# A change to a kernel

A Trainium2 kernel in raw Bass. Each change is traced through the code before it is run; then its result is given, and at the end why.

## The inputs

From the reference program:

~~~python
kernel_name = 'mk_adaln_d1_jaxref_r4_8b40f5'
~~~

The reference program's inputs, by name, type and shape:

~~~text
L0_attn_x: float32 [4, 1024, 256]
L0_attn_Wq: float32 [256, 256]
L0_attn_bq: float32 [256]
L0_attn_Wk: float32 [256, 256]
L0_attn_bk: float32 [256]
L0_attn_Wv: float32 [256, 256]
L0_attn_bv: float32 [256]
L0_ffn_gate_w: float32 [256, 8]
L0_ffn_dense_1_w: float32 [8, 1024, 256]
L0_ffn_dense_1_b: float32 [8, 1024]
L0_ffn_dense_2_w: float32 [8, 256, 512]
L0_ffn_dense_2_b: float32 [8, 256]
L0_c: float32 [4, 256]
L0_wmod: float32 [256, 1536]
~~~

## The kernel

This version passes the check below. Parts that the changes do not touch are left out, as marked.

~~~python
import math
from contextlib import ExitStack
import numpy as np
import concourse.bass as bass
from concourse import mybir
ALU = mybir.AluOpType
ACT = mybir.ActivationFunctionType
F32 = mybir.dt.float32
BF16 = mybir.dt.bfloat16
FP16 = mybir.dt.float16
I32 = mybir.dt.int32
U32 = mybir.dt.uint32
AX_X = mybir.AxisListType.X
P = 128
BATCH, SEQ, D = 4, 1024, 256
TOKENS = BATCH * SEQ
KD = D // P
EXPERTS, HID = 8, 512
KF = HID // P
TOP_K = 2
BLK = 512
NBLK = TOKENS // BLK
TPB = BLK // P
TILES = TOKENS // P
PAIRS = TOKENS * TOP_K
PCOLS = PAIRS // P
SUB = 2
MT = SUB * P
BIG = PAIRS // MT
SMALL = EXPERTS - 1
MOE_TILES = BIG + SMALL
SLOT_COLS = SUB * BIG + SMALL
ROW = 2 * D + 4
OUT_ROWS = TOKENS + SUB * P
EPS_UNIT, EPS_LN = 1e-8, 1e-5
ALPHA, LIMIT = 1.702, 9.0
KEY, VAL, QRY = 0, 1, 2
SX, SW, SH = 8.0, 64.0, 16.0
SUP = SX * SW
GLU_TOP = LIMIT / (1.0 + math.exp(-ALPHA * LIMIT))
XG = 6
# ... lines 42 to 59 stand in the diff
    items = []
    for t in range(-1, NBLK + 2):
        if t + 1 < NBLK:
            items += [("z", t + 1, i) for i in range(6)]
        if t == -1:
# ... lines 65 to 85 left out
def adaln_moe_kernel(nc, x, wqkv, bqkv, gate_w, w1, b1, w2, b2, c_t, wmod, dft, idft, ident, tri, iota, ramp, out):
# ... lines 87 to 95 left out
    with ExitStack() as ctx:
        def sb(name, shape, dt=F32):
            return ctx.enter_context(nc.sbuf_tensor(name, shape, dt))
        def sem(name):
            return ctx.enter_context(nc.semaphore(name))
# ... lines 101 to 113 left out
        iota_sb = iota_all[:, 0:P]
        pcol = iota_all[:, P:P + 1]
# ... lines 116 to 119 left out
        def carve(n):
            cursor[0] += n
            assert cursor[0] <= REGION, cursor
            return region[:, cursor[0] - n:cursor[0]]
# ... lines 124 to 127 left out
        NB = BLK + TPB
# ... lines 129 to 145 left out
        NF = 2 * P + 1
# ... lines 147 to 175 left out
        w2_sb = carve(EXPERTS * KF * D).bitcast(FP16).rearrange("p (a n) -> p a n", a=2)
        xg_raw = carve(XG * SUB * ROW)
        xg = xg_raw.bitcast(FP16).rearrange("p (s u d) -> p s u d", s=XG, u=SUB)
        xg_rows = xg_raw.bitcast(I32).rearrange("p (s u d) -> p s u d", s=XG, u=SUB)
        xg_t = carve(2 * SUB * D).bitcast(FP16).rearrange("p (s c n) -> p s c n", s=2, c=2 * KD)
        gs = carve(SUB * HID).rearrange("p (f n) -> p f n", f=KF)
        vv = carve(2 * SUB * HID).rearrange("p (s f n) -> p s f n", s=2, f=KF)
        hid = carve(2 * SUB * HID).bitcast(FP16).rearrange("p (s a f n) -> p s a f n", s=2, a=2, f=KF)
        cursor[0] = max(cursor[0], extra_at + 2 * WCH)
        b1_t = carve(EXPERTS * 2 * KF).rearrange("p (e a q) -> p e a q", e=EXPERTS, a=2)
# ... lines 186 to 191 stand in the diff
        pw_now = carve(2 * SUB).rearrange("p (s u) -> p s u", s=2)
        te_cmp = carve(SLOT_COLS * EXPERTS).rearrange("p (i e) -> p i e", e=EXPERTS)
        col_e = carve(SLOT_COLS)
        perm = carve(3 * SLOT_COLS).rearrange("p (a i) -> p a i", a=3)
        tile_e = carve(TE)
        words = carve(SIX + 1)
        spare = carve(SUB)
# ... lines 199 to 202 left out
        hi_hot = carve(SLOT_COLS * PCOLS // 2).bitcast(FP16).rearrange("p (i c) -> p i c", c=PCOLS)
        hi_val = carve(SLOT_COLS * PCOLS // 2).bitcast(FP16).rearrange("p (i c) -> p i c", c=PCOLS)
        PARTS = 4
        PC = PCOLS // PARTS
        in_part = carve(PCOLS // 2).bitcast(FP16)
        part_at = carve(PARTS)
        placed = carve(PARTS * SLOT_COLS).rearrange("p (q i) -> p q i", q=PARTS)
        placed_k = carve(PARTS * SLOT_COLS).rearrange("p (q i) -> p q i", q=PARTS)
        cursor[0] = EXPERTS * KF * D + 12 * TPB
        lo_hot = carve(P * PCOLS // 2).bitcast(FP16).rearrange("p (i c) -> p i c", c=PCOLS)
        ramp_sb = carve((P + 1) * PCOLS // 2).bitcast(FP16)
# ... lines 214 to 231 left out
        odd_e, room = carve(SMALL), carve(1)
# ... lines 233 to 237 left out
        ps = ctx.enter_context(nc.psum_tensor("ps", [P, 8, 512], F32))
        TP, OUT, ROT0 = 0, 2, 4
# ... lines 240 to 259 left out
        (route, w_exp, perm_mm, tiles_ready, w_sub, top_max, top_idx, ramp_in, early_ready, base_ready, late_ready,
         late_mm, rank_mm, lo_made, hi_made, row_made, first_tp, first_x) = (
            sem(n) for n in ("route w_exp perm_mm tiles_ready w_sub top_max top_idx ramp_in early_ready base_ready "
# ... lines 263 to 271 left out
        gathered = sems("gathered", XG)
# ... lines 273 to 291 left out
        LAST = NBLK - 1
# ... lines 293 to 298 left out
        def load_weights(sp, n):
# ... lines 300 to 305 left out
            at = (n if n < W1_CHUNKS else W2_ORDER[n - W1_CHUNKS]) * WCH
            src = (w1 if n < W1_CHUNKS else w2)[:, at:at + WCH]
            sp.dma_start(staged(n), src).then_inc(w_in[stage_of(n)], 16)
        def parts_of(n):
            if n < W1_CHUNKS:
                return [w1_sb[:, a, n * WCH:(n + 1) * WCH] for a in (HI, LO)]
            at = W2_ORDER[n - W1_CHUNKS] * WCH
            return [w2_sb[:, a, at:at + WCH] for a in (HI, LO)]
        @block.sync
        def _(sp):
# ... lines 316 to 324 left out
            sp.dma_start(mod_tab, mod_rows.bitcast(I32)).then_inc(mod_out, 16)
            sp.wait_ge(mod_out, 16)
            sp.dma_start(mod_bc.bitcast(I32), mod_tab[:, 0:3, :].partition_broadcast(P)).then_inc(mod_in, 16)
            sp.dma_start(gb_bc[:].bitcast(I32), mod_tab[0:2, 3, :].partition_broadcast(P)).then_inc(gb_in, 16)
            for n in range(2, 6):
                load_weights(sp, n)
            for t in range(LAST):
                sp.wait_ge(x2_sum, 16 * (t + 1))
                sp.dma_start(out_blk[t], x2).then_inc(x2_out, 16)
                if t == 2:
                    sp.wait_ge(gb_out, 16 * 2)
                    sp.dma_start(gb_bc[:].bitcast(I32), mod_tab[2:4, 3, :].partition_broadcast(P)).then_inc(gb_in, 16)
# ... lines 337 to 341 left out
                if t == BATCH + 1:
                    sp.dma_start(out[TOKENS:OUT_ROWS, :].rearrange("(u p) d -> p u d", p=P), gb_bc[:, 0:SUB, :]).then_inc(spare_out, 16)
# ... lines 344 to 369 left out
            for t in range(2, MOE_TILES):
                sp.wait_ge(gathered[t % XG], moved(t, XG))
# ... lines 372 to 378 left out
        def _(pe):
            def transform_weights():
                pe.wait_ge(wraw_in, 32)
                for c in range(3):
                    for kd in range(KD):
                        for ke in range(KD):
                            mm = pe.matmul(ps[:, c * KD + kd, 0:NF], wraw[:, c, ke, kd * P:(kd + 1) * P],
                                           dft_sb[:, ke, :], start=(ke == 0), stop=(ke == KD - 1))
                        mm.then_inc(pe_setup, 1)
                scale_columns()
                pe.wait_ge(bq_in, 32)
                for r in range(3):
                    for ke in range(KD):
                        lhs = dft_sb[:, ke, r * P:(r + 1) * P] if r < 2 else alt_rep
                        mm = pe.matmul(ps[:, 6, 3 * r:3 * r + 3], lhs, bq_sb[:, ke, :],
                                       start=(ke == 0), stop=(ke == KD - 1))
                mm.then_inc(pe_setup, 1)
            def scale_columns():
                pe.wait_ge(sca_in, 16)
                pe.wait_ge(silu_done, 1)
                for w in range(2):
                    for kd in range(KD):
                        for ke in range(KD):
                            at = w * D + kd * P
                            mm = pe.matmul(ps[:, 7, (w * KD + kd) * BATCH:(w * KD + kd + 1) * BATCH],
                                           wmod_sb[:, ke, at:at + P], c_silu[:, ke, :],
                                           start=(ke == 0), stop=(ke == KD - 1))
                mm.then_inc(sca_mm, 1)
            def modulation_rows():
                pe.wait_ge(wmod_in, 16)
                for half in range(2):
                    for ke in range(KD):
                        mm = pe.matmul(ps[0:BATCH, OUT + half, :], c_silu[:, ke, :],
                                       wmod_sb[:, ke, (2 + 2 * half) * D:(4 + 2 * half) * D],
                                       start=(ke == 0), stop=(ke == KD - 1))
                    mm.then_inc(mod_mm, 1)
            def transpose_rows(src, t, done):
                for k in range(KD):
                    for j in range(TPB):
                        mm = pe.transpose(ps[:, TP + k, j * P:(j + 1) * P], src[:, j, k * P:(k + 1) * P],
                                          ident_sb[:])
                    mm.then_inc(done, 1)
# ... lines 421 to 431 left out
            def transform(t):
                for i in range(6):
                    c, r = i // 2, i % 2
                    bank_free(pe, ("z", t, i))
                    for k in range(KD):
                        if i == 0:
                            pe.wait_ge(ht_ready, KD * t + k + 1)
                        mm = pe.matmul(rot(("z", t, i)), w_spec[:, c, k, r * P:(r + 1) * P], h_t[:, k, :],
                                       start=(k == 0), stop=(k == KD - 1))
                    mm.then_inc(z_mm, 1)
            def nyquist_cols(t):
# ... lines 443 to 447 left out
                for j in range(TPB):
                    for k in range(KD):
                        mm = pe.matmul(rot(("ny", t, 0))[:, 3 * j:3 * j + 3], h_t[:, k, j * P:(j + 1) * P],
                                       w_spec[:, :, k, 2 * P], start=False, stop=(j == TPB - 1 and k == KD - 1))
                mm.then_inc(nymm, 1)
# ... lines 453 to 459 left out
            def gate_rows(t):
                pe.wait_ge(h2_lo, t + 1)
                pe.wait_ge(ht_ready, KD * min(t + 4, NBLK))
                for k in range(KD):
                    bank = ps[:, TP + k, :].bitcast(FP16)
                    for a in (HI, LO):
                        for j in range(TPB):
                            mm = pe.transpose(bank[:, a * BLK + j * P:a * BLK + (j + 1) * P],
                                              h2_parts[:, j, a, k * P:(k + 1) * P], ident_h[:])
                    mm.then_inc(tp2_done, 1)
            def gate(t):
                pe.wait_ge(h2t_ready, KD * (t + 1))
                bank_free(pe, ("gate", t, 0))
                for j in range(TPB):
                    n = 0
                    for k in range(KD):
                        cols = h_t[:, k, :].bitcast(FP16)
                        for xa, wa in SPLIT:
                            mm = pe.matmul(rot(("gate", t, 0))[:, j * EXPERTS:(j + 1) * EXPERTS],
# ... lines 479 to 481 left out
                mm.then_inc(gate_mm, 1)
            def low_piece(t, i):
                if t == 0:
                    pe.wait_ge(gate_split, 4)
                n, at = 2 * t + i // 2, (i % 2) * BLK
# ... lines 487 to 491 left out
            def low_weights(t):
                for i in range(4):
                    n, at = 2 * t + i // 2, (i % 2) * BLK
# ... lines 495 to 500 left out
            def nyquist_row(t):
                pe.wait_ge(ny_done, t + 1)
                bank_free(pe, ("row", t, 0))
                for j in range(TPB):
                    mm = pe.transpose(rot(("row", t, 0))[0:1, j * P:(j + 1) * P], ny_g[:, j:j + 1], ident_sb[:])
                mm.then_inc(row_mm, 1)
            def inverse(t):
# ... lines 508 to 511 left out
                for j in range(TPB):
# ... lines 513 to 522 left out
                    mm = pe.matmul(cols, prod[:, 0, IM, j * P:(j + 1) * P], idft_ga[:, IM, :], start=False, stop=True)
                    if t == LAST and j == 1:
                        mm.then_inc(l_idft, 1)
                mm.then_inc(idft_done, 1)
# ... lines 527 to 531 left out
            def rank_all():
# ... lines 533 to 535 left out
                for at, n, hot, before in ((0, C1, picked, ahead), (C1, C2, picked2, ahead2)):
# ... lines 537 to 539 left out
                    mm = pe.matmul(cols, tri_b[0:1, 1, :], base_b[0:1, :].unsqueeze(2).to_broadcast([1, EXPERTS, n]),
                                   start=False, stop=True)
                mm.then_inc(rank_mm, 1)
            def last_rows(h):
                pe.wait_ge(l_lo, h + 1)
                for k in range(KD):
                    bank = ps[:, TP + k, :].bitcast(FP16)
                    for a in (HI, LO):
                        for j in (2 * h, 2 * h + 1):
                            mm = pe.transpose(bank[:, a * BLK + j * P:a * BLK + (j + 1) * P],
                                              h2_parts[:, j, a, k * P:(k + 1) * P], ident_h[:])
                    mm.then_inc(l_tp, 1)
            def last_gate(h):
                pe.wait_ge(l_ht, KD * (h + 1))
                bank_free(pe, ("gate", LAST, 0))
                for j in (2 * h, 2 * h + 1):
                    n = 0
                    for k in range(KD):
                        cols = h_t[:, k, :].bitcast(FP16)
                        for xa, wa in SPLIT:
                            mm = pe.matmul(rot(("gate", LAST, 0))[:, j * EXPERTS:(j + 1) * EXPERTS],
# ... lines 561 to 563 left out
                mm.then_inc(l_gate, 1)
            def place_pairs():
                pe.wait_ge(l_x2, 2)
                for c in range(PCOLS):
                    q = c // PC
# ... lines 569 to 575 stand in the diff
            for t in range(-1, NBLK):
                if t == -1:
                    project(0)
                    transform(0)
                    nyquist_cols(0)
# ... lines 581 to 619 left out
            rank_totals()
            rank_all()
            low_weights(9)
            place_pairs()
            pe.wait_ge(w_lo[1], 2 * 10)
# ... lines 625 to 633 stand in the diff
                mm.then_inc(first_tp, 1)
            def up(t, s, e, landed, between=None, wide=MT):
                if landed is None:
                    pe.wait_ge(first_x, t + 1)
                else:
                    pe.wait_ge(xgt[s], landed)
                for half in range(2):
                    for a, freed, done in ((0, gs_ready, up_g), (1, v_ready, up_v)):
                        if not isinstance(t, int) or t >= 1:
                            pe.wait_ge(freed, 2 * t + half - 1)
                        for f in (2 * half, 2 * half + 1):
                            n = 0
                            for k in range(KD):
                                for wa in (HI, LO):
                                    w = w1_sb[:, wa, bass.ds(e * (KD * 2 * HID) + (k * 2 + a) * HID + f * P, P)]
                                    for xa in (HI, LO)[:2 - wa]:
                                        mm = pe.matmul(ps[:, GV + 2 * half + a, (f % 2) * MT:(f % 2) * MT + wide], w,
                                                       xg_t[:, s, xa * KD + k, 0:wide],
                                                       start=(n == 0), stop=(n == 3 * KD - 1))
                                        n += 1
                        mm.then_inc(done, 1)
                    if half == 0 and between is not None:
                        between()
            def down(t, s, e, used, parts=SUB):
                pe.wait_ge(hid_ready, t + 1)
                if used is not None:
                    pe.wait_ge(y_ready, used)
                for u in range(parts):
                    n = 0
                    for k in range(KF):
                        for wa in (HI, LO):
                            w = w2_sb[:, wa, bass.ds(e * (KF * D) + k * D, D)]
                            for xa in (HI, LO)[:2 - wa]:
                                mm = pe.matmul(ps[:, YB + s, u * D:(u + 1) * D], hid[:, s, xa, k, u * P:(u + 1) * P], w,
                                               start=(n == 0), stop=(n == 3 * KF - 1))
                                n += 1
                mm.then_inc(down_done, 1)
            def experts(n):
                word = pe.value_load(te_word[0:1, bass.ds(n, 1)], min_val=0, max_val=8 ** (XG + 1) - 1)
                return [word >> (3 * m) & 7 for m in range(XG + 1)]
            def six_turns(n, first=False):
# ... lines 675 to 688 stand in the diff
            with pe.Fori(1, ROUNDS) as n:
                six_turns(n)
            e = experts(ROUNDS)
            for t in range(XG * ROUNDS, MOE_TILES):
                if t + 1 < MOE_TILES:
                    up(t + 1, (t + 1) % 2, e[t % XG + 1], moved(t + 1, 2, 2), wide=P * subs(t + 1))
                down(t, t % 2, e[t % XG], rows_to(t - 1), parts=subs(t))
        @block.scalar
        def _(act):
            nc.scalar.dma_start(c_sb, c_t).then_inc(c_in, 16)
            nc.scalar.dma_start(dft_sb, dft[:, :, 0:NF]).then_inc(wraw_in, 16)
            nc.scalar.dma_start(ident_sb[:], ident).then_inc(ident_in, 16)
# ... lines 701 to 708 left out
            def weights_in():
                for n in range(6):
                    act.wait_ge(pe_setup, n + 1)
                    nc.scalar.activation(w_spec[:, n // KD, n % KD, :], ps[:, n, 0:NF], ACT.Copy).then_inc(act_setup, 1)
# ... lines 713 to 716 left out
                nc.scalar.activation(sca_t.rearrange("p w k b -> p (w k b)"), ps[:, 7, 0:4 * BATCH],
                                     ACT.Copy).then_inc(sca_copied, 1)
                act.wait_ge(pe_setup, 7)
                nc.scalar.activation(bias_f, ps[:, 6, 0:9], ACT.Copy).then_inc(act_setup, 1)
            def modulation_rows():
                for half in range(2):
                    act.wait_ge(mod_mm, half + 1)
                    nc.scalar.activation(mod_rows[:, 2 * half:2 * half + 2, :],
                                         ps[0:BATCH, OUT + half, :].rearrange("b (m d) -> b m d", m=2),
                                         ACT.Copy).then_inc(mod_copied, 1)
# ... lines 727 to 751 left out
            def evacuate(t):
# ... lines 753 to 779 left out
                nc.scalar.activation(z[:, t % 2, :, RE, BLK:NB], cols, ACT.Copy).then_inc(ny_out, 1)
# ... lines 781 to 787 left out
            def gate_rows(t):
                for k in range(KD):
# ... lines 790 to 792 left out
                    nc.scalar.activation(h_t[:, k, :].bitcast(FP16), ps[:, TP + k, :].bitcast(FP16),
                                         ACT.Copy).then_inc(h2t_ready, 1)
            def gate(t):
                act.wait_ge(gate_mm, t + 1)
                nc.scalar.activation(gates[:, t * TPB:(t + 1) * TPB, :],
                                     rot(("gate", t, 0))[:, 0:TPB * EXPERTS].rearrange("p (j e) -> p j e", j=TPB),
                                     ACT.Copy, scale=1.0 / (SX * SW)).then_inc(gate_ready, 1)
            def residual(t):
# ... lines 801 to 803 left out
                nc.scalar.activation(x2, ps[:, OUT:OUT + 2, :].rearrange("p a (j d) -> p (a j) d", d=D),
                                     ACT.Copy).then_inc(x2_ready, 1)
            def split_rows(t):
# ... lines 807 to 812 left out
                nc.scalar.activation(h2_parts[:, :, HI, :], x2, ACT.Copy).then_inc(h2_hi, 1)
            def split_weights(n):
# ... lines 815 to 819 left out
                nc.scalar.activation(parts_of(n)[HI], staged(n), ACT.Copy, scale=SW).then_inc(w_hi, 1)
            def low_piece(t, i):
# ... lines 822 to 824 left out
                nc.scalar.activation(parts_of(2 * t + i // 2)[LO][:, (i % 2) * BLK:(i % 2 + 1) * BLK],
                                     rot(("lo", t, i)), ACT.Copy).then_inc(w_lo[i // 2], 1)
            def low_weights(t):
                act.wait_ge(g_ready, 2 * NBLK)
                for i in range(4):
                    act.wait_ge(lo_mm, 4 * t + i + 1)
                    nc.scalar.activation(parts_of(2 * t + i // 2)[LO][:, (i % 2) * BLK:(i % 2 + 1) * BLK],
                                         ps[:, TP + i % 2, :], ACT.Copy).then_inc(w_lo[i // 2], 1)
            def last_residual(h):
                act.wait_ge(l_idft if h == 0 else idft_done, 1 if h == 0 else NBLK)
                act.wait_ge(nymm, NBLK)
                nc.scalar.activation(x_last[:, 2 * h:2 * h + 2, :],
                                     ps[:, OUT + h, :].rearrange("p (j d) -> p j d", d=D), ACT.Copy).then_inc(l_x2, 1)
# ... lines 838 to 841 left out
            def last_split(h):
# ... lines 843 to 845 left out
                nc.scalar.activation(h2_parts[:, 2 * h:2 * h + 2, HI, :], x2[:, 2 * h:2 * h + 2, :],
                                     ACT.Copy).then_inc(l_hi, 1)
            def last_rows(h):
                for k in range(KD):
                    act.wait_ge(l_tp, KD * h + k + 1)
                    both = [v.bitcast(FP16).rearrange("p (a n) -> p a n", a=2)[:, :, h * 2 * P:(h + 1) * 2 * P]
                            for v in (h_t[:, k, :], ps[:, TP + k, :])]
                    nc.scalar.activation(both[0], both[1], ACT.Copy).then_inc(l_ht, 1)
            def last_gate(h):
                act.wait_ge(l_gate, h + 1)
                at = LAST * TPB + 2 * h
                cols = rot(("gate", LAST, 0))[:, 2 * h * EXPERTS:(2 * h + 2) * EXPERTS]
                nc.scalar.activation(gates[:, at:at + 2, :], cols.rearrange("p (j e) -> p j e", j=2),
# ... lines 859 to 866 stand in the diff
                nc.scalar.activation(prod[0:1, 0, IM, 0:BLK], rot(("row", t, 0))[0:1, :], ACT.Copy).then_inc(row_ready, 1)
            weights_in()
            project(1)
            spectra(0)
# ... lines 871 to 943 left out
            def gate_half(t, e, between=None, wide=MT):
                for half in range(2):
                    act.wait_ge(up_g, 2 * t + half + 1)
                    if half == 0 and (not isinstance(t, int) or t >= 1):
                        act.wait_ge(h_ready, t)
                    for f in range(2):
                        ins = nc.scalar.activation(gs[:, 2 * half + f, 0:wide], ps[:, 4 + 2 * half, f * MT:f * MT + wide],
                                                   ACT.Gelu_apprx_sigmoid, scale=1.0 / SUP,
                                                   bias=b1_t[:, bass.ds(e, 1), 0, 2 * half + f])
                    ins.then_inc(gs_ready, 1)
                    if half == 0 and between is not None:
                        between()
            def high(t, s, wide=MT):
                act.wait_ge(h_ready, t + 1)
                if not isinstance(t, int) or t >= 2:
                    act.wait_ge(down_done, t - 1)
                nc.scalar.activation(hid[:, s, HI, :, 0:wide], vv[:, s, :, 0:wide], ACT.Copy,
                                     scale=SH / SUP).then_inc(hid_hi, 1)
            def experts(n):
                word = act.value_load(te_word[0:1, bass.ds(n, 1)], min_val=0, max_val=8 ** (XG + 1) - 1)
                return [word >> (3 * m) & 7 for m in range(XG + 1)]
# ... lines 965 to 979 stand in the diff
            e = experts(ROUNDS)
            for t in range(XG * ROUNDS, MOE_TILES - 1):
                gate_half(t + 1, e[t % XG + 1], wide=P * subs(t + 1))
                high(t + 1, (t + 1) % 2, wide=P * subs(t + 1))
        @block.vector
        def _(dve):
            V = nc.vector
            V.memset(eps_col, EPS_LN)
            V.memset(ny_run[:, 0:1], 0.0)
# ... lines 989 to 1008 left out
            def modulation():
# ... lines 1010 to 1012 left out
                V.tensor_scalar(mod_tmp, g, 0.0, 2.0, ALU.is_ge, ALU.mult).then_inc(mod_ready, 1)
# ... lines 1014 to 1042 left out
            def bind(t):
# ... lines 1044 to 1075 left out
                first = t % 2 == 0
                at, kv = t % 2 * TPB, prod[:, 0, RE, BLK:NB]
# ... lines 1078 to 1141 left out
            def done(*group):
                for ins in group:
                    ins.then_inc(route, 1)
                steps[0] += len(group)
                dve.wait_ge(route, steps[0])
# ... lines 1147 to 1211 left out
            for h in range(2):
                last_moments(h)
            for h in range(2):
                last_ln2(h)
            for h in range(2):
# ... lines 1217 to 1223 stand in the diff
            top2(LAST)
            dve.wait_ge(top_max, NBLK)
            V.tensor_tensor(pw_tmp[:, 0, :], best[:, :, 1], best[:, :, 0], ALU.subtract).then_inc(w_sub, 1)
            dve.wait_ge(top_idx, NBLK)
            picks(C1, PCOLS, picked2, keep2, ahead2).then_inc(late_ready, 1)
            count, pairs, odd, pairs_f, odd_f, upto, odds, first, before, lift_e, from_e, at_e = (
                small[:, i, :] for i in range(12))
            dve.wait_ge(late_mm, 1)
            done(V.tensor_scalar(count.bitcast(I32), rot(("row", LAST, 0))[:, 0:EXPERTS], float(P - 1), None, ALU.add))
            done(V.tensor_scalar(pairs.bitcast(I32), count.bitcast(I32), 8, 1, ALU.logical_shift_right,
                                 ALU.logical_shift_left),
                 V.tensor_scalar(odd.bitcast(I32), count.bitcast(I32), 7, 1, ALU.logical_shift_right, ALU.bitwise_and))
            done(V.tensor_copy(small[:, 3:5, :], small[:, 1:3, :].bitcast(I32)))
# ... lines 1237 to 1239 left out
            V.tensor_scalar(base_b, first, float(P), None, ALU.mult).then_inc(base_ready, 1)
            done(V.tensor_scalar(room, upto[:, EXPERTS - 1:EXPERTS], float(SUB * BIG), None, ALU.max))
            done(V.scalar_tensor_tensor(out=lift_e, in0=before, scalar=room, in1=upto, op0=ALU.add, op1=ALU.subtract))
            done(V.scalar_tensor_tensor(out=lift_e, in0=before, scalar=float(SMALL), in1=lift_e, op0=ALU.is_lt,
                                        op1=ALU.mult), V.tensor_scalar(from_e, upto, float(P), None, ALU.mult))
            done(V.tensor_tensor(at_e, lift_e, upto, ALU.add), V.memset(pw_row, 0.0))
            done(V.tensor_scalar(lift_e, lift_e, float(P), None, ALU.mult), V.tensor_tensor(at_e, at_e, odd_f, ALU.mult))
# ... lines 1247 to 1260 left out
            done(V.tensor_reduce(rank, sel, AX_X, ALU.add))
# ... lines 1262 to 1264 left out
            done(V.scalar_tensor_tensor(out=lo16, in0=hi16, scalar=-float(P), in1=rank, op0=ALU.mult, op1=ALU.add))
# ... lines 1266 to 1268 left out
            for q in range(PARTS):
                part = slice(q * PC, (q + 1) * PC)
                wide = [P, SLOT_COLS, PC]
                low_hot(q * PC, (q + 1) * PC)
                V.tensor_tensor(hi_hot[:, :, part], ramp_i[:, 0:SLOT_COLS, part],
                                hi16[:, part].unsqueeze(1).to_broadcast(wide), ALU.is_equal).then_inc(hi_made, 1)
                dve.wait_ge(hi_made, q + 1)
                V.tensor_tensor(hi_val[:, :, part], hi_hot[:, :, part],
                                in_part[:, part].unsqueeze(1).to_broadcast(wide), ALU.mult).then_inc(row_made, 1)
            rounds = tile_e.rearrange("p (n m) -> p n m", m=XG)
            spots_at = iota_sb[:, SUB * BIG:SLOT_COLS].unsqueeze(2)
            small_shape = [P, SMALL, EXPERTS]
            done(V.tensor_tensor(te_cmp, iota_sb[:, 0:SLOT_COLS].unsqueeze(2).to_broadcast([P, SLOT_COLS, EXPERTS]),
                                 upto.unsqueeze(1).to_broadcast([P, SLOT_COLS, EXPERTS]), ALU.is_ge),
                 V.tensor_tensor(odd_at, spots_at.to_broadcast(small_shape), at_e.unsqueeze(1).to_broadcast(small_shape),
                                 ALU.is_equal), V.memset(tile_e, 0.0))
            done(V.tensor_tensor(odd_at, odd_at, iota_sb[:, 0:EXPERTS].unsqueeze(1).to_broadcast(small_shape), ALU.mult),
                 V.tensor_reduce(col_e, te_cmp, AX_X, ALU.add))
# ... lines 1287 to 1317 stand in the diff
                                            op0=ALU.mult, op1=ALU.add))
            V.scalar_tensor_tensor(out=te_word, in0=rounds[:, 1:SIX + 2, 0], scalar=float(8 ** XG), in1=words,
                                   op0=ALU.mult, op1=ALU.add).then_inc(tiles_ready, 1)
            done(*[V.tensor_scalar(perm[:, 2, u::SUB], perm[:, 1, u::SUB], 0.0, spare[:, u:u + 1],
                                   ALU.is_equal, ALU.mult) for u in range(SUB)])
            V.scalar_tensor_tensor(out=scatter_idx, in0=perm[:, 1, :], scalar=-1.0, in1=perm[:, 2, :],
                                   op0=ALU.add, op1=ALU.add).then_inc(tiles_ready, 1)
            dve.wait_ge(tiles_ready, 4)
# ... lines 1326 to 1333 left out
            flat = xg_raw.rearrange("p (s u d) -> p s u d", s=XG, u=SUB)
            gains, weights = flat[:, :, :, D:2 * D], flat[:, :, :, 2 * D:2 * D + 2]
            def hidden(t, s, e, wide=MT):
                for half in range(2):
                    dve.wait_ge(up_v, 2 * t + half + 1)
                    for f in range(2):
                        ins = V.tensor_scalar(vv[:, s, 2 * half + f, 0:wide], ps[:, 5 + 2 * half, f * MT:f * MT + wide],
                                              b1_t[:, bass.ds(e, 1), 1, 2 * half + f], (LIMIT + 1.0) * SUP,
                                              ALU.add, ALU.min)
                    ins.then_inc(v_ready, 1)
                dve.wait_ge(gs_ready, 2 * t + 2)
                V.tensor_scalar(gs[:, :, 0:wide], gs[:, :, 0:wide], GLU_TOP, None, ALU.min).then_inc(gs_clip, 1)
                dve.wait_ge(gs_clip, t + 1)
                dve.wait_ge(v_ready, 2 * t + 2)
                V.scalar_tensor_tensor(out=vv[:, s, :, 0:wide], in0=vv[:, s, :, 0:wide], scalar=(1.0 - LIMIT) * SUP,
                                       in1=gs[:, :, 0:wide], op0=ALU.max, op1=ALU.mult).then_inc(h_ready, 1)
            def low(t, s, wide=MT):
                dve.wait_ge(hid_hi, t + 1)
                V.scalar_tensor_tensor(out=hid[:, s, LO, :, 0:wide], in0=vv[:, s, :, 0:wide], scalar=SH / SUP,
                                       in1=hid[:, s, HI, :, 0:wide], op0=ALU.mult, op1=ALU.subtract).then_inc(hid_ready, 1)
            def rows_out(t, s, q, e, free, col, at, parts=SUB):
                for u in range(parts):
                    V.tensor_scalar(pw_now[:, s, u:u + 1], weights[:, q, u, 1:2], second[:, bass.ds(col + u, 1)],
                                    weights[:, q, u, 0:1], ALU.mult, ALU.add).then_inc(pw_set, 1)
                if free is not None:
                    dve.wait_ge(scattered[s], free)
                dve.wait_ge(down_done, t + 1)
                for u in range(parts):
                    V.scalar_tensor_tensor(out=y_sb[:, s, u, :], in0=ps[:, 2 + s, u * D:(u + 1) * D],
                                           scalar=1.0 / (SH * SW), in1=b2_bc[:, bass.ds(e * D, D)],
                                           op0=ALU.mult, op1=ALU.add).then_inc(y_mid, 1)
                for u in range(parts):
                    dve.wait_ge(pw_set, at + u + 1)
                    dve.wait_ge(y_mid, at + u + 1)
                    V.scalar_tensor_tensor(out=y_sb[:, s, u, :], in0=y_sb[:, s, u, :], scalar=pw_now[:, s, u:u + 1],
                                           in1=gains[:, q, u, :], op0=ALU.mult, op1=ALU.mult).then_inc(y_ready, 1)
            def experts(n):
                word = dve.value_load(te_word[0:1, bass.ds(n, 1)], min_val=0, max_val=8 ** (XG + 1) - 1)
                return [word >> (3 * m) & 7 for m in range(XG + 1)]
# ... lines 1373 to 1388 stand in the diff
            e = experts(ROUNDS)
            for t in range(XG * ROUNDS, MOE_TILES):
                if t + 1 < MOE_TILES:
                    hidden(t + 1, (t + 1) % 2, e[t % XG + 1], wide=P * subs(t + 1))
                rows_out(t, t % 2, t % XG, e[t % XG], moved(t - 2, 2), col_of(t), rows_to(t), parts=subs(t))
                if t + 1 < MOE_TILES:
                    low(t + 1, (t + 1) % 2, wide=P * subs(t + 1))
        @block.gpsimd
        def _(pool):
# ... lines 1398 to 1424 left out
            def gather(t, u):
                at = col_of(t) + u
                if t >= XG:
                    if t - XG < 2:
                        pool.wait_ge(first_tp, t - XG + 1)
# ... lines 1430 to 1437 stand in the diff
                pool.wait_ge(y_ready, rows_to(t) + u + 1)
                if u == 0 and t >= 1:
                    pool.wait_ge(scattered[1 - t % 2], moved(t - 1, 2))
                G.indirect_dma_start(out=out,
                                     out_offset=bass.IndirectOffsetOnAxis(ap=scatter_idx[:, at:at + 1], axis=0),
                                     in_=y_sb[:, t % 2, u, :], in_offset=None, compute_op=ALU.add
                                     ).then_inc(scattered[t % 2], 16)
            pool.wait_ge(tiles_ready, 1)
# ... lines 1446 to 1450 left out
            for t in range(XG):
                if t == 2:
                    pool.wait_ge(tiles_ready, 2)
                if t >= 3:
                    pool.wait_ge(up_g, t - 2)
                for u in range(subs(t)):
                    gather(t, u)
            pool.wait_ge(tiles_ready, 4)
            for t in range(MOE_TILES):
                for u in range(subs(t)):
# ... lines 1461 to 1516 left out
~~~

## The check

Each version is built for the chip and then run in the instruction-level simulator with its race detector on. The run must end, and the outputs must be finite and agree with the reference within bounds. A version can fail by a data race, a semaphore race, a deadlock, NaN or inf, wrong values, a read of memory that it has not written, or a refusal by the build. The simulator fills memory that was never written with NaN and refuses most reads of bytes that still belong to an earlier tile. The race detector takes semaphore waits and drains, with what follows from them, as order. Queue order serves between TensorE's matmuls and transposes, except in the row-tile case below; on another engine it does not order a compute instruction's write after an earlier compute instruction's read, whatever the distance. It also counts as data races, when nothing orders them, two engines on one PSUM bank and 32-partition quadrant, reads included; two matmuls from different row tiles of one tiling mode into one bank and quadrant; and two Pool instructions in which different Q7 cores both read or both write the same 16 partitions, the cores being counted from each operand's start partition. A wait on an engine's compute instruction covers its earlier compute instructions. Most reads of SBUF or PSUM bytes last written under another tensor's name are refused, padding included.

## Change 1, to the kernel above

~~~diff
--- before.py
+++ after.py
@@ -42,18 +42,19 @@
 SIX = MOE_TILES // XG
 TE = XG * (SIX + 2)
 ROUNDS = MOE_TILES // XG
-EVEN, ODD = 3 * SUB, 2 * SUB + 1
+EVEN, ODD = 2 * SUB + 1, 3 * SUB
 AROUND = EVEN + ODD
+SO_FAR = [0] + [1 + SUB * m for m in range(XG)]
 HI, LO = 0, 1
 SPLIT = ((HI, HI), (LO, HI), (HI, LO))
 WCH = 1024
 RE, IM = 0, 1
 def subs(t):
-    return 1 if t % XG == XG - 1 or t == MOE_TILES - 1 else SUB
+    return 1 if t == MOE_TILES - 1 or t % XG == 0 and t < XG * ROUNDS else SUB
 def rows_to(t):
     return sum(subs(i) for i in range(t))
 def col_of(t):
-    return SUB * ((XG - 1) * (t // XG) + t % XG) if subs(t) == SUB else SUB * BIG + t // XG
+    return rows_to(t) - min((t + XG - 1) // XG, ROUNDS) if subs(t) == SUB else SUB * BIG + t // XG
 def moved(t, ring, first=0):
     return 16 * sum(subs(i) for i in range(first + (t - first) % ring, t + 1, ring))
 def psum_plan():
@@ -186,6 +187,9 @@
         b2_bc = carve(EXPERTS * D)
         y_sb = w_stage[:, 1, 0:2 * SUB * D].rearrange("p (s u d) -> p s u d", s=2, u=SUB)
         gather_idx = carve(SLOT_COLS).bitcast(I32)
+        near_idx = carve(2 * SUB).bitcast(I32)
+        near_at, near_k = (carve(8 * SUB).rearrange("p (x i) -> p x i", x=8) for _ in range(2))
+        near_second, near_perm, near_part = carve(2 * SUB), carve(2 * SUB), carve(8)
         scatter_idx = carve(SLOT_COLS).bitcast(I32)
         te_word = carve(SIX + 1).bitcast(I32)
         second = carve(SLOT_COLS)
@@ -569,7 +573,7 @@
                     if c % PC == 0:
                         pe.wait_ge(lo_made, q + 1)
                         pe.wait_ge(row_made, q + 1)
-                    mm = pe.matmul(ps[:, OUT, q * SLOT_COLS:(q + 1) * SLOT_COLS], lo_hot[:, :, c], hi_val[:, :, c],
+                    mm = pe.matmul(ps[:, OUT, q * P:q * P + SLOT_COLS], lo_hot[:, :, c], hi_val[:, :, c],
                                    start=(c % PC == 0), stop=(c % PC == PC - 1))
                 mm.then_inc(perm_mm, 1)
             transform_weights()
@@ -625,9 +629,9 @@
             low_weights(10)
             YB, GV = 2, 4
             def first_rows(t):
-                pe.wait_ge(gathered[t], 16 * SUB)
+                pe.wait_ge(gathered[t], 16 * subs(t))
                 bank = ps[:, 3 - t, :].bitcast(FP16)
-                for u in range(SUB):
+                for u in range(subs(t)):
                     for c in range(2 * KD):
                         mm = pe.transpose(bank[:, c * MT + u * P:c * MT + (u + 1) * P], xg[:, t, u, c * P:(c + 1) * P],
                                           ident_h[:])
@@ -675,14 +679,14 @@
                 e = experts(n)
                 for m in range(XG):
                     t, k = XG * n + m, m + 1
-                    arrived = EVEN * n + k // 2 * SUB if k % 2 == 0 else ODD * n + min(k // 2 * SUB, ODD - SUB)
-                    up(t + 1, k % 2, e[k], None if first and m == 0 else 16 * arrived, wide=MT if k != XG - 1 else P)
-                    down(t, m % 2, e[m], None if first and m < 2 else AROUND * n + (SUB * (m - 1) if m else -1),
-                         parts=SUB if m < XG - 1 else 1)
+                    arrived = EVEN * n + min(k // 2 * SUB, EVEN) if k % 2 == 0 else ODD * n + k // 2 * SUB
+                    up(t + 1, k % 2, e[k], None if first and m == 0 else 16 * arrived, wide=MT if k < XG else P)
+                    down(t, m % 2, e[m], None if first and m < 2 else AROUND * n + (SO_FAR[m - 1] if m else -SUB),
+                         parts=SUB if m else 1)
             pe.wait_ge(tiles_ready, 4)
             e = experts(0)
             first_rows(0)
-            up(0, 0, e[0], None, between=lambda: first_rows(1))
+            up(0, 0, e[0], None, between=lambda: first_rows(1), wide=P)
             for i in range(2):
                 pe.wait_ge(w_lo[i], W_CHUNKS)
             six_turns(0, first=True)
@@ -859,8 +863,9 @@
                                      ACT.Copy, scale=1.0 / (SX * SW)).then_inc(l_gates, 1)
             def first_rows(t):
                 act.wait_ge(first_tp, t + 1)
-                nc.scalar.activation(xg_t[:, t].rearrange("p c n -> p (c n)"), ps[:, 3 - t, :].bitcast(FP16),
-                                     ACT.Copy).then_inc(first_x, 1)
+                n = P * subs(t)
+                nc.scalar.activation(xg_t[:, t, :, 0:n], ps[:, 3 - t, :].bitcast(FP16).rearrange(
+                    "p (c n) -> p c n", c=2 * KD)[:, :, 0:n], ACT.Copy).then_inc(first_x, 1)
             def nyquist_row(t):
                 act.wait_ge(row_mm, t + 1)
                 act.wait_ge(g_ready, 2 * (t + 1))
@@ -965,15 +970,15 @@
             def six_turns(n):
                 e = experts(n)
                 for m in range(XG):
-                    t, wide = XG * n + m, MT if m + 1 != XG - 1 else P
+                    t, wide = XG * n + m, MT if m + 1 < XG else P
                     gate_half(t + 1, e[m + 1], wide=wide)
                     high(t + 1, (m + 1) % 2, wide=wide)
             act.wait_ge(tiles_ready, 4)
             act.wait_ge(bias_in, 16 * 2)
             e = experts(0)
             first_rows(0)
-            gate_half(0, e[0], between=lambda: first_rows(1))
-            high(0, 0)
+            gate_half(0, e[0], between=lambda: first_rows(1), wide=P)
+            high(0, 0, wide=P)
             six_turns(0)
             with act.Fori(1, ROUNDS) as n:
                 six_turns(n)
@@ -1217,7 +1222,10 @@
                 last_low(h)
             early_picks()
             done(V.tensor_scalar(in_part, ramp_c, pcol1[:, 0:1], None, ALU.add),
-                 V.tensor_scalar(part_at, iota_sb[:, 0:PARTS], float(P * PC // TOP_K), None, ALU.mult))
+                 V.tensor_scalar(part_at, iota_sb[:, 0:PARTS], float(P * PC // TOP_K), None, ALU.mult),
+                 V.tensor_scalar(near_part.rearrange("p (q h) -> p q h", h=2),
+                                 iota_sb[:, 0:PARTS].unsqueeze(2).to_broadcast([P, PARTS, 2]),
+                                 float(P * PC // TOP_K), None, ALU.mult))
             top2(LAST - 1)
             dve.wait_ge(early_ready, 1)
             done(V.tensor_copy(picked2[:, :, 0], ahead[:, :, C1]))
@@ -1287,31 +1295,42 @@
             wide_e = col_e[:, 0:SUB * BIG].rearrange("p (i u) -> p i u", u=SUB)[:, :, 0]
             loop_e = wide_e[:, 0:(XG - 1) * ROUNDS].rearrange("p (n m) -> p n m", m=XG - 1)
             few_e = col_e[:, SUB * BIG:SLOT_COLS]
+            done(*[V.tensor_scalar(spare[:, u:u + 1], pcol, float(TOKENS + u * P + 1), None, ALU.add)
+                   for u in range(SUB)])
+            dve.wait_ge(perm_mm, 1)
+            quarters = ps[:, OUT, :].rearrange("p (q i) -> p q i", q=PARTS)
+            halves = ps[:, OUT, :].rearrange("p (x i) -> p x i", x=2 * PARTS)[:, :, 0:SUB]
+            wide = [P, PARTS, SLOT_COLS]
+            near = [P, 2 * PARTS, SUB]
+            done(V.scalar_tensor_tensor(out=near_at, in0=halves, scalar=1.0,
+                                        in1=near_part.unsqueeze(2).to_broadcast(near), op0=ALU.is_ge,
+                                        op1=ALU.mult),
+                 V.tensor_scalar(near_k, halves, float(P * PC // TOP_K + 1), None, ALU.is_ge))
+            done(V.tensor_tensor(near_at, near_at, halves, ALU.add),
+                 V.tensor_reduce(near_second, near_k.rearrange("p (q h) i -> p (h i) q", q=PARTS), AX_X, ALU.add))
+            done(V.tensor_reduce(near_perm, near_at.rearrange("p (q h) i -> p (h i) q", q=PARTS), AX_X, ALU.add))
+            done(V.scalar_tensor_tensor(out=near_perm, in0=near_second, scalar=-float(P * PC // TOP_K), in1=near_perm,
+                                        op0=ALU.mult, op1=ALU.add))
+            V.tensor_scalar(near_idx, near_perm, -1.0, 0.0, ALU.add, ALU.max).then_inc(tiles_ready, 1)
+            spots = quarters[:, :, 0:SLOT_COLS]
+            done(V.scalar_tensor_tensor(out=placed, in0=spots, scalar=1.0, in1=part_at.unsqueeze(2).to_broadcast(wide),
+                                        op0=ALU.is_ge, op1=ALU.mult),
+                 V.tensor_scalar(placed_k, spots, float(P * PC // TOP_K + 1), None, ALU.is_ge))
+            done(V.tensor_tensor(placed, placed, spots, ALU.add),
+                 V.tensor_reduce(second, placed_k.rearrange("p q i -> p i q"), AX_X, ALU.add))
+            done(V.tensor_reduce(perm[:, 0, :], placed.rearrange("p q i -> p i q"), AX_X, ALU.add))
+            done(V.scalar_tensor_tensor(out=perm[:, 1, :], in0=second, scalar=-float(P * PC // TOP_K),
+                                        in1=perm[:, 0, :], op0=ALU.mult, op1=ALU.add))
+            V.tensor_scalar(gather_idx, perm[:, 1, :], -1.0, 0.0, ALU.add, ALU.max).then_inc(tiles_ready, 1)
             done(V.tensor_reduce(odd_e, odd_at, AX_X, ALU.add),
-                 V.tensor_scalar(rounds[:, 0:ROUNDS, 0:XG - 1], loop_e, float(EXPERTS - 1), None, ALU.min),
+                 V.tensor_scalar(rounds[:, 0:ROUNDS, 1:XG], loop_e, float(EXPERTS - 1), None, ALU.min),
                  V.tensor_scalar(rounds[:, ROUNDS, 0:BIG - (XG - 1) * ROUNDS], wide_e[:, (XG - 1) * ROUNDS:],
                                  float(EXPERTS - 1), None, ALU.min),
                  V.scalar_tensor_tensor(out=few_e, in0=few_e, scalar=float(EXPERTS), in1=few_e, op0=ALU.is_lt,
                                         op1=ALU.mult))
-            done(V.tensor_tensor(rounds[:, 0:ROUNDS, XG - 1], few_e[:, 0:ROUNDS], odd_e[:, 0:ROUNDS], ALU.add),
+            done(V.tensor_tensor(rounds[:, 0:ROUNDS, 0], few_e[:, 0:ROUNDS], odd_e[:, 0:ROUNDS], ALU.add),
                  V.tensor_tensor(rounds[:, ROUNDS, MOE_TILES - 1 - XG * ROUNDS:MOE_TILES - XG * ROUNDS], few_e[:, ROUNDS:],
                                  odd_e[:, ROUNDS:], ALU.add))
-            done(*[V.tensor_scalar(spare[:, u:u + 1], pcol, float(TOKENS + u * P + 1), None, ALU.add)
-                   for u in range(SUB)])
-            dve.wait_ge(perm_mm, 1)
-            spots = ps[:, OUT, 0:PARTS * SLOT_COLS].rearrange("p (q i) -> p q i", q=PARTS)
-            for i in (slice(0, 2 * SUB), slice(2 * SUB, SLOT_COLS)):
-                n = i.stop - i.start
-                done(V.scalar_tensor_tensor(out=placed[:, :, i], in0=spots[:, :, i], scalar=1.0,
-                                            in1=part_at.unsqueeze(2).to_broadcast([P, PARTS, n]),
-                                            op0=ALU.is_ge, op1=ALU.mult),
-                     V.tensor_scalar(placed_k[:, :, i], spots[:, :, i], float(P * PC // TOP_K + 1), None, ALU.is_ge))
-                done(V.tensor_tensor(placed[:, :, i], placed[:, :, i], spots[:, :, i], ALU.add),
-                     V.tensor_reduce(second[:, i], placed_k[:, :, i].rearrange("p q i -> p i q"), AX_X, ALU.add))
-                done(V.tensor_reduce(perm[:, 0, i], placed[:, :, i].rearrange("p q i -> p i q"), AX_X, ALU.add))
-                done(V.scalar_tensor_tensor(out=perm[:, 1, i], in0=second[:, i], scalar=-float(P * PC // TOP_K),
-                                            in1=perm[:, 0, i], op0=ALU.mult, op1=ALU.add))
-                V.tensor_scalar(gather_idx[:, i], perm[:, 1, i], -1.0, 0.0, ALU.add, ALU.max).then_inc(tiles_ready, 1)
             done(V.tensor_copy(words, rounds[:, 0:SIX + 1, 0]))
             for m in range(1, XG):
                 done(V.scalar_tensor_tensor(out=words, in0=rounds[:, 0:SIX + 1, m], scalar=float(8 ** m), in1=words,
@@ -1373,16 +1392,16 @@
             def six_turns(n, first=False):
                 e = experts(n)
                 for m in range(XG):
-                    t, s, wide = XG * n + m, m % 2, MT if m + 1 != XG - 1 else P
+                    t, s, wide = XG * n + m, m % 2, MT if m + 1 < XG else P
                     hidden(t + 1, 1 - s, e[m + 1], wide=wide)
-                    free = (EVEN if s == 0 else ODD) * n + m // 2 * SUB
+                    free = ODD * n + m // 2 * SUB if s else EVEN * n + max(m // 2 * SUB - 1, 0)
                     rows_out(t, s, m, e[m], None if first and m < 2 else 16 * free,
-                             SUB * (XG - 1) * n + SUB * m if m < XG - 1 else SUB * BIG + n,
-                             AROUND * n + SUB * m, parts=SUB if m < XG - 1 else 1)
+                             SUB * (XG - 1) * n + SUB * (m - 1) if m else SUB * BIG + n,
+                             AROUND * n + SO_FAR[m], parts=SUB if m else 1)
                     low(t + 1, 1 - s, wide=wide)
             e = experts(0)
-            hidden(0, 0, e[0])
-            low(0, 0)
+            hidden(0, 0, e[0], wide=P)
+            low(0, 0, wide=P)
             six_turns(0, first=True)
             with dve.Fori(1, ROUNDS) as n:
                 six_turns(n)
@@ -1430,8 +1449,9 @@
                     else:
                         pool.wait_ge(xgt[t % 2], moved(t - XG, 2, 2))
                     pool.wait_ge(y_ready, rows_to(t - XG) + u + 1)
+                idx = near_idx[:, SUB * (1 - t) + u:SUB * (1 - t) + u + 1] if t < 2 else gather_idx[:, at:at + 1]
                 G.indirect_dma_start(out=xg_rows[:, t % XG, u, :], out_offset=None, in_=h_scratch,
-                                     in_offset=bass.IndirectOffsetOnAxis(ap=gather_idx[:, at:at + 1], axis=0)
+                                     in_offset=bass.IndirectOffsetOnAxis(ap=idx, axis=0)
                                      ).then_inc(gathered[t % XG], 16)
             def scatter(t, u):
                 at = col_of(t) + u
~~~

### Trace

1. Hunks, in order.
- Constants: EVEN=5, ODD=6, AROUND=11, SO_FAR=[0,1,3,5,7,9,11]. `subs` and `col_of` make the narrow tile the first of each six.
- Carves: near_idx, near_at, near_k, near_second, near_perm and near_part, 52 words in all.
- place_pairs: each quarter of bank OUT starts at q*128.
- PE, ACT first_rows: `subs(t)` parts.
- PE, ACT, DVE six_turns: new xgt, y_ready and scattered thresholds, new widths; tile 0 at width P.
- DVE: near_part is added, near_idx comes first, then one gather_idx, with the odd_e/rounds work moved behind them.
- Pool: tiles 0 and 1 gather through near_idx.

2. Constants. BIG=32, SMALL=7, MOE_TILES=39, SLOT_COLS=71, ROUNDS=6. `subs` is 1 at t=0,6,12,18,24,30 and at 38, which makes seven narrow tiles. Tiles 36 and 37 give 2, because `t < XG * ROUNDS` fails. col_of: t=1 gives 1-1=0; t=7 gives 12-2=10; t=36 gives 66-6=60; t=37 gives 62; t=38 gives 64+6=70. Every slot 0 to 70 is named once.

3. Bank OUT (2). The last quarter ends at 384+71=455, below 512. Each quarter's start=True clears the bank's written bits, but earlier quarters are finished and keep their data, as the Trainium skill says of first_mm (PSUM). `halves` takes columns 64x and 64x+1, which are slots 0, 1, 64 and 65 of each quarter, all written. Columns 71 to 127 of a quarter are not read.

4. near arithmetic. x=2q+h, and near_part holds 1024q for both h. The reduce view "(h i) q" has h step 2 and i step 1, so it merges to four contiguous words with q step 4. Order in near_perm: slots 0, 1, 64, 65. Pool for t=0 uses column 2+0, slot 64=col_of(0). For t=1 it uses columns 0 and 1, slots 0 and 1. Each DVE instruction has at most one PSUM tensor input. The chain is ordered by `done`.

5. Does first_rows(1) overwrite bank 2 while DVE still reads `quarters`? The gather of tile 1 may now land early. PE has `pe.wait_ge(tiles_ready, 4)` before first_rows, and the fourth increment follows the DVE reads. Still four increments: near_idx, gather_idx, te_word, scatter_idx. Closed.

6. Moved odd_e/rounds work: it now runs after tiles_ready 1, beside gathers into xg. Taking w2_sb at offset 0, xg would be words 8192 to 14384. lo_hot starts at 8240 and ramp_sb ends at 16464; odd_e is carved later, so past xg if the cursor is not reset in the left-out lines 214-231. odd_at's place is not printed. te_cmp and col_e are in the persistent part. Nothing printed makes a conflict. near_part's earlier occupant is not printed either.

7. Thresholds in DVE. rows_out `free`, even s: m=0 gives 5n, m=2 gives 5n+1, m=4 gives 5n+3, equal to all scatters of even tiles up to t-2. Odd s: 6n, 6n+2, 6n+4. `at` is 11n+SO_FAR[m]=rows_to(t). down's `used`: m=0 gives 11n-2=rows_to(6n-1), and m=1 gives 11n. These agree.

8. Expert words: rounds[:, n, 0] is small slot n, and 1:6 are wide tiles 5n to 5n+4. rounds[:, 6, 0:2] are wide 30 and 31, tiles 36 and 37, and rounds[:, 6, 2] is tile 38. Column picks in DVE, 10n+2(m-1) and 64+n, agree with col_of.

9. up's xgt waits. Even k: evens from 2 to 6n+k. n=0,k=2: 2. k=4: 4. k=6 is tile 6: 2+2+1=5, and min(6,5)=5. A middle trip, n=3,k=6, tile 24: 15+5=20 parts, and the real total is 4*5+1-1=20. The last trip is n=5, `with pe.Fori(1, ROUNDS)`, m=5, k=6, tile 36. Real total: six rounds of evens 30, less tile 0's 1, plus 2, equals 31 parts, 496. The code waits for 16*(25+5)=480. moved(36,2,2)=496 as well. Before this trip the count after tile 34 is 29 parts, 464.

10. Is tile 36 really wide in the other streams? Pool gathers `for u in range(subs(t))`, two parts. The tail runs `down(t, t % 2, ..., parts=subs(t))` at t=36, parts 2, and rows_out with parts=2. But its up, gate_half, high, hidden and low are issued in the rolled loop's last trip with `wide=MT if k < XG else P`, thus 128 columns. The rolled body has one width for tile 6n+6, correct for n=0 to 4 and wrong for n=5.

11. Consequence for data. hid[:, 0, :, :, 128:256] still holds tile 34's second half. down(36), u=1 multiplies those stale but written values by tile 36's expert, and the scatter adds them to slot 61's rows. Slot 61 is occupied whenever `upto` reaches 62; 8192 pairs fill at least 64 columns, and the even part lies around 64, so it normally is. Values finite and wrong.

12. Consequence for the semaphore. xgt[0] goes 464, 480, 496 as tile 36's two parts land, if each part is its own DMA of 16, which `moved` and the one-semaphore-per-slot scheme indicate (the issuing lines after `sp.wait_ge(gathered[t % XG], moved(t, XG))` are left out). PE waits for 480 with both in flight. The Trainium skill's DMA page says two DMAs in flight on one semaphore can fill each other's count, and that completion is not FIFO per issuing engine. So either part's increment can meet the 480 wait, and part 0, which PE reads, may be the one not landed. Every other xgt wait names the full total.

13. Can a later wait close it? No other wait on xgt[0] comes before the `up(36)` matmuls. The tail's wait for tile 37 is on xgt[1]. Nothing closes it.

14. Weighing. Step 12 is met at up(36), before any output is compared, and it is a wait that different increments can meet. Step 11 gives wrong rows at the end on every schedule if the run is allowed to finish. The forecast is that the run is stopped for the semaphore race first. Wrong values are the close alternative, should the left-out transpose lines order the parts.

Verdict before the run: it fails with a semaphore race (chance of passing: 3 in 100).

### Result

The version failed with a semaphore race.

~~~text
SemaphoreRace: PE (I-11054) waits for semaphore $227 xgt0 >= 480, which can be met by SP (I-297) (incremented it to 480) and also by SP (I-298) (incremented it to 496): on hardware the wait may pass after either.
~~~

## Trying a fix

Steps 10 and 12 found it: `xgt0 >= 480` is PE's wait for tile 36 in trip n=5, and SP's I-297 and I-298 reach 480 and 496. Making tile 36 narrow, with 37 and 38 wide, fits the rolled body's waits and widths in every stream; step 11's stale half goes too.

~~~diff
--- before.py
+++ after.py
@@ -51,9 +51,9 @@
 RE, IM = 0, 1
 def subs(t):
-    return 1 if t == MOE_TILES - 1 or t % XG == 0 and t < XG * ROUNDS else SUB
+    return 1 if t % XG == 0 else SUB
 def rows_to(t):
     return sum(subs(i) for i in range(t))
 def col_of(t):
-    return rows_to(t) - min((t + XG - 1) // XG, ROUNDS) if subs(t) == SUB else SUB * BIG + t // XG
+    return rows_to(t) - (t + XG - 1) // XG if subs(t) == SUB else SUB * BIG + t // XG
 def moved(t, ring, first=0):
     return 16 * sum(subs(i) for i in range(first + (t - first) % ring, t + 1, ring))
@@ -1325,11 +1325,9 @@
             done(V.tensor_reduce(odd_e, odd_at, AX_X, ALU.add),
                  V.tensor_scalar(rounds[:, 0:ROUNDS, 1:XG], loop_e, float(EXPERTS - 1), None, ALU.min),
-                 V.tensor_scalar(rounds[:, ROUNDS, 0:BIG - (XG - 1) * ROUNDS], wide_e[:, (XG - 1) * ROUNDS:],
+                 V.tensor_scalar(rounds[:, ROUNDS, 1:BIG - (XG - 1) * ROUNDS + 1], wide_e[:, (XG - 1) * ROUNDS:],
                                  float(EXPERTS - 1), None, ALU.min),
                  V.scalar_tensor_tensor(out=few_e, in0=few_e, scalar=float(EXPERTS), in1=few_e, op0=ALU.is_lt,
                                         op1=ALU.mult))
-            done(V.tensor_tensor(rounds[:, 0:ROUNDS, 0], few_e[:, 0:ROUNDS], odd_e[:, 0:ROUNDS], ALU.add),
-                 V.tensor_tensor(rounds[:, ROUNDS, MOE_TILES - 1 - XG * ROUNDS:MOE_TILES - XG * ROUNDS], few_e[:, ROUNDS:],
-                                 odd_e[:, ROUNDS:], ALU.add))
+            done(V.tensor_tensor(rounds[:, 0:SMALL, 0], few_e, odd_e, ALU.add))
             done(V.tensor_copy(words, rounds[:, 0:SIX + 1, 0]))
             for m in range(1, XG):
~~~

Tile 36 now has one part, so `xgt[0]` totals 29+1=30 parts, exactly 480, and width P is right. There are still 32 wide and 7 narrow tiles; `col_of` gives slots 70, 60 and 62 for tiles 36 to 38, and `rounds` puts their experts at 0, 1 and 2. The risks are a left-out line that assumes a narrow tile 38, and a fault later in the tail or in the values. Both look less likely than a pass. Chance of passing: 85 in 100.

The patched version passed the check.

The run confirms that with tile 36 narrow the build, the race detector and the value comparison all pass; it was not run on a chip. The patch cures the fault: the rolled wait now names the full total, and tile 36 is computed at the width its consumers use. It adds no wait and gives up only the one-part last tile, since tile 38 is now wide. No run tested its four edits (`subs`, `col_of` and the two fills of `rounds`) apart.

## Why change 1 failed

The rule that decides the case is that a rolled body has one formula for its look-ahead tile, so, unless the last trip is written apart or the formula allows for it, the tile after the last trip must have the size of every tile 6n+6 before it. Tile 36 had two parts where the others had one, so the wait for 480 was one part short of 496. The second part's increment was ordered neither after the wait nor after the increments that the wait counted. The original kernel had EVEN = 6 and put the narrow tile at m = 5; there tile 6n+6 was wide even for n = 5, and its wait was for 30 + 6 = 36 parts, all of them.

A chip can be harmed too: the Trainium skill's DMA page says that two DMAs in flight can fill one semaphore's count and complete out of order, so PE may read part 0 of tile 36 before it has landed.

The trace in hindsight. Steps 9, 10, 12 and 13 decided it. Step 12 inferred, with left-out lines open, that each part adds its own 16; the message settles that by naming two SP instructions. Step 11's claim that slot 61 is normally occupied, and so the wrong values in step 14, rests on the routing counts and was not run. Step 6 left the scratch overlaps open on unprinted carves; the patched version keeps that order of work and passed, so the check found no fault there.

To carry over. When the odd-sized item moves to the start of each rolled round, recount the look-ahead of the last trip: the item after the loop may not have the size that the loop's widths and semaphore totals assume.
